# A change to a kernel

A Trainium2 kernel in raw Bass. Each change is traced through the code before it is run; then its result is given, and at the end why.

## The inputs

From the reference program:

~~~python
kernel_name = 'mk_macaron_d1_jaxref_r8_38d75e'
_drawn_inputs = setup_inputs
def setup_inputs(seed: int=0):
    np.random.seed(seed)
    _w = jnp.asarray
    def _L0_attn_setup():
        import jax, jax.numpy as jnp
        import numpy as np
        D_MODEL = 128
        Q_HEADS = 16
        KV_HEADS = 4
        HEAD_DIM = D_MODEL // Q_HEADS
        KV_DIM = HEAD_DIM * KV_HEADS
        GROUPS = Q_HEADS // KV_HEADS
        LN_EPS = 1e-05
        NEG_INF = -10000000000.0
        key = jax.random.key(seed)
        ks = jax.random.split(key, 6)
        b, n = (2, 256)
        def xavier(k, fan_in, fan_out):
            limit = np.sqrt(6.0 / (fan_in + fan_out)).astype(np.float32)
            return jax.random.uniform(k, (fan_in, fan_out), jnp.float32, -limit, limit)
        return {'x': jax.random.normal(ks[0], (b, n, D_MODEL), jnp.float32), 'Wq': xavier(ks[1], D_MODEL, D_MODEL), 'bq': jnp.zeros((D_MODEL,), jnp.float32), 'Wk': xavier(ks[2], D_MODEL, KV_DIM), 'bk': jnp.zeros((KV_DIM,), jnp.float32), 'Wv': xavier(ks[3], D_MODEL, KV_DIM), 'bv': jnp.zeros((KV_DIM,), jnp.float32), 'ln_g': jnp.ones((D_MODEL,), jnp.float32), 'ln_b': jnp.zeros((D_MODEL,), jnp.float32), 'Wo': xavier(ks[4], D_MODEL, D_MODEL), 'bo': jnp.zeros((D_MODEL,), jnp.float32)}
    _L0_attn_in = _L0_attn_setup()
    def _L0_ffn_setup():
        import jax, jax.numpy as jnp
        import numpy as np
        DIM = 128
        HIDDEN = 384
        SCALE = 1.0 / 127.0
        def _dequant(w_int, dtype):
            return w_int.astype(dtype) * jnp.asarray(SCALE, dtype)
        key = jax.random.key(seed)
        k_x, k_g, k_u, k_d = jax.random.split(key, 4)
        x = jax.random.normal(k_x, (4, 256, DIM), dtype=jnp.float32)
        w_gate = jax.random.randint(k_g, (HIDDEN, DIM), -127, 128, dtype=jnp.int32)
        w_up = jax.random.randint(k_u, (HIDDEN, DIM), -127, 128, dtype=jnp.int32)
        w_down = jax.random.randint(k_d, (DIM, HIDDEN), -127, 128, dtype=jnp.int32)
        return {'x': x, 'w_gate': w_gate, 'w_up': w_up, 'w_down': w_down}
    _L0_ffn_in = _L0_ffn_setup()
    _d = {'L0_attn_x': _L0_attn_in['x'], 'L0_attn_Wq': _L0_attn_in['Wq'], 'L0_attn_bq': _L0_attn_in['bq'], 'L0_attn_Wk': _L0_attn_in['Wk'], 'L0_attn_bk': _L0_attn_in['bk'], 'L0_attn_Wv': _L0_attn_in['Wv'], 'L0_attn_bv': _L0_attn_in['bv'], 'L0_attn_ln_g': _L0_attn_in['ln_g'], 'L0_attn_ln_b': _L0_attn_in['ln_b'], 'L0_attn_Wo': _L0_attn_in['Wo'], 'L0_attn_bo': _L0_attn_in['bo'], 'L0_ffn_w_gate': _L0_ffn_in['w_gate'], 'L0_ffn_w_up': _L0_ffn_in['w_up'], 'L0_ffn_w_down': _L0_ffn_in['w_down']}
    _x0 = _d['L0_attn_x']
    _d['L0_attn_x'] = jax.random.normal(jax.random.fold_in(jax.random.key(seed), 1), (8, 512, 128), dtype=_x0.dtype)
    del _x0
    return _d
def setup_inputs(seed=0):
    import zlib
    import numpy as np
    out = dict(_drawn_inputs(seed))
    spreads = {'L0_attn_bq': (0.0, 0.8),
     'L0_attn_bk': (0.0, 0.8),
     'L0_attn_bv': (0.0, 0.8),
     'L0_attn_ln_g': (1.0, 0.6),
     'L0_attn_ln_b': (0.0, 0.8),
     'L0_attn_bo': (0.0, 0.8)}
    factors = {'L0_attn_Wq': 8.0, 'L0_attn_Wk': 8.0, 'L0_attn_Wv': 8.0, 'L0_attn_Wo': 7.215}
    for name, (base, spread) in spreads.items():
        noise = np.random.default_rng([zlib.crc32(name.encode()), seed]).standard_normal(out[name].shape)
        drawn = base * np.exp(spread * noise) if base else spread * noise
        out[name] = jnp.asarray(drawn.astype(out[name].dtype))
    for name, factor in factors.items():
        out[name] = (out[name] * factor).astype(out[name].dtype)
    return out
~~~

## The kernel

This version passes the check below.

~~~python
from contextlib import ExitStack
import numpy as np
import concourse.bass as bass
from concourse import mybir
F32 = mybir.dt.float32
F16 = mybir.dt.float16
BF16 = mybir.dt.bfloat16
I32 = mybir.dt.int32
ALU = mybir.AluOpType
ACT = mybir.ActivationFunctionType
AX = mybir.AxisListType
P = 128
ENTRIES, TOKENS, D = 8, 512, 128
TILES = TOKENS // P
G, H, HD = 4, 4, 8
KB = 32
BLOCKS = TOKENS // KB
CHUNKS = 3
HIDDEN = CHUNKS * P
EPS = 1e-5
WSCALE = 2.0 ** -7
QSCALE = float(HD) ** -0.5
TANH_SCALE = 0.5 * 128.0 / 127.0
FFN_SCALE = 0.25 * (128.0 / 127.0) ** 3
MASKED = -1e30
PROBS_RING = 8
ADDED = 9
PACK = {}
_at = 0
for _name, _n in (("wqkv", G * P + 2 * P), ("wo", D), ("ln_b", P), ("bo", D),
                  ("bq", G), ("bk", 1), ("bv", 1), ("ln_g", 1), ("ident", P), ("mask_s", P), ("mask_t", P),
                  ("eye", KB), ("block", H * HD), ("low_q", 1), ("low_k", 1), ("neg_half", TILES), ("eps", TILES), ("minus_one", TILES), ("zero", 1)):
    PACK[_name] = (_at, _at + _n)
    _at += _n
PACKED = _at
SCORE_TILES = [(t, tuple(range(h, h + n))) for t in range(BLOCKS)
               for n in ((4 if t < 4 else 2 if t < 8 else 1),) for h in range(0, H, n)]
FIRST_HALF = sum(t < BLOCKS // 2 for t, _ in SCORE_TILES)
def spread(stage, pieces, start, end, cost=None):
    cost = cost or [1] * len(pieces)
    total, at, placed = sum(cost), 0, []
    for piece, c in zip(pieces, cost):
        placed.append((start + (end - start) * at / total, (stage,) + piece))
        at += c
    return placed
def timeline():
    placed = spread("S", [("keys", 0)] + [("queries", g) for g in range(G)] + [("values", 0)], *AT_PROJECTIONS)
    scores = spread("S", [("scores", s) for s in range(len(SCORE_TILES))], *AT_SCORES,
                    [KB * (t + 1) * len(heads) + 130 for t, heads in SCORE_TILES])
    placed += scores
    placed += [(scores[FIRST_HALF][0] - 1e-6, ("S", "maxima", 0)), (AT_SCORES[1], ("S", "maxima", 1))]
    probs = spread("P", [("probs", u) for u in range(BLOCKS)], *AT_PROBS,
                   [TOKENS - KB * u + 60 for u in range(BLOCKS)])
    placed += probs
    places = [at for at, _ in probs] + [AT_PROBS[1]] * 2
    placed += [(places[u + 1] + 1e-6, ("P", "mix", u)) for u in range(BLOCKS)]
    placed += [(at, ("B",) + piece) for at, piece in AT_BACK]
    placed += [(at, ("F",) + piece) for at, piece in AT_FRONT]
    return [item for _, item in sorted(placed, key=lambda x: x[0])]
AT_PROJECTIONS = (0.0, 0.07)
AT_SCORES = (0.11, 0.97)
AT_PROBS = (0.03, 0.95)
AT_BACK = [(0.04, ("sums", 0)), (0.10, ("turn_out", 0)), (0.14, ("stats", "inner")), (0.21, ("norm", "inner")),
           (0.24, ("turn", "inner")), (0.30, ("out_proj", 0)), (0.34, ("stats", "ln3")), (0.41, ("norm", "ln3")),
           (0.45, ("turn", "ln3")), (0.52, ("hidden", 0)), (0.55, ("gated", 0)),
           (0.60, ("hidden", 1)), (0.63, ("gated", 1)),
           (0.68, ("hidden", 2)), (0.71, ("gated", 2)), (0.85, ("down", 0))]
AT_FRONT = [(0.01, ("stats", "ln1")), (0.08, ("norm", "ln1")), (0.12, ("turn", "ln1")),
            (0.17, ("hidden", 0)), (0.20, ("gated", 0)),
            (0.26, ("hidden", 1)), (0.29, ("gated", 1)),
            (0.36, ("hidden", 2)), (0.39, ("gated", 2)), (0.55, ("down", 0)), (0.60, ("carry", 0)),
            (0.61, ("stats", "ln2")), (0.70, ("norm", "ln2")), (0.80, ("turn", "ln2"))]
def work_uses(item):
    stage, what, k = item
    n = {"keys": 1, "queries": 1, "values": 1, "scores": 1, "sums": 1, "turn_out": 2, "turn": 1,
         "hidden": 2, "down": 1, "out_proj": 1}.get(what, 0)
    return [(stage, what, k, j) for j in range(n)]
SCORE_BANKS, OTHER_BANKS = 2, 2
UP_ON_GPSIMD = (("F", 0), ("B", 0))
UPS = {stage: [k for s, k in UP_ON_GPSIMD if s == stage] for stage in "FB"}
WORK = SCORE_BANKS + OTHER_BANKS
ST_BANKS = 3
STAGES = "FSPB"
NORM_ON_SCALAR = ("ln1", "ln2", "inner", "ln3")
class Plan:
    def __init__(self, order):
        self.items = order
        uses = [u for item in order for u in work_uses(item)]
        scores = [u for u in uses if u[1] == "scores"]
        others = [u for u in uses if u[1] != "scores"]
        shift = others.index(LN2_TURN) if LN2_TURN in others else 0
        self.slot = {u: i % SCORE_BANKS for i, u in enumerate(scores)}
        self.slot.update({u: SCORE_BANKS + (i - shift) % OTHER_BANKS for i, u in enumerate(others)})
        self.fills, self.rank = [0] * WORK, {}
        for u in uses:
            self.fills[self.slot[u]] += 1
            self.rank[u] = self.fills[self.slot[u]]
LN2_TURN = ("F", "turn", "ln2", 0)
PLANS = {kind: Plan([item for item in timeline() if item[0] in kind]) for kind in ("F", "FS", "FSP", "FSPB", "SPB", "PB", "B")}
UNITS = [(u, g, n) for u in range(BLOCKS) for n in (1 if TOKENS - KB * u > 256 else 2 if TOKENS - KB * u >= 128 else 4,)
         for g in range(0, G, n)]
assert len(UNITS) % ST_BANKS == 0
UNITS_UPTO = [sum(1 for v, _, _ in UNITS if v <= u) for u in range(BLOCKS)]
class Step:
    LEAD = {"F": 2, "S": 1, "P": 0, "B": -1}
    def __init__(self, b, parity):
        self.b, self.parity = b, parity
        self.before = {stage: b + lead for stage, lead in self.LEAD.items()}
        self.stages = STAGES
        if isinstance(b, int):
            self.stages = self.kind(b)
            self.before = {stage: min(max(n, 0), ENTRIES) for stage, n in self.before.items()}
        self.plan = PLANS[self.stages]
    def kind(self, b):
        return "".join(stage for stage in STAGES if 0 <= b + self.LEAD[stage] < ENTRIES)
    def upto(self, stage, per, k):
        return self.before[stage] * per + k
    def slot(self, use):
        return self.plan.slot[use]
    def work(self, use):
        return self.work_before(self.slot(use)) + self.plan.rank[use]
    def work_before(self, slot):
        if isinstance(self.b, int):
            return sum(PLANS[self.kind(b)].fills[slot] for b in range(-2, self.b))
        full = PLANS[STAGES].fills[slot]
        return self.b * full + (sum(PLANS[self.kind(b)].fills[slot] for b in range(-2, 1)) - full)
def wait_for(eng, sem, value):
    if not isinstance(value, int) or value > 0:
        eng.wait_ge(sem, value)
def macaron(nc, x, packed, wgu, wd, out):
    x_v = x.rearrange("e (i p) d -> e p i d", p=P)
    out_v = out.rearrange("e (i p) d -> e p i d", p=P)
    with ExitStack() as ctx:
        def sb(name, shape, dt=F32):
            return ctx.enter_context(nc.sbuf_tensor(name, [P] + shape, dt))
        def sem(name):
            return ctx.enter_context(nc.semaphore(name))
        params = sb("params", [PACKED])
        def par(name):
            a, z = PACK[name]
            return params[:, a:z]
        wgu_i = sb("wgu_i", [2 * HIDDEN], I32)
        wd_i = sb("wd_i", [HIDDEN], I32)
        wgu_s = sb("wgu_s", [2 * HIDDEN], F16)
        wd_s = sb("wd_s", [HIDDEN])
        NQKV = G * P + 2 * P
        w_hi = sb("w_hi", [NQKV], F16)
        w_lo = sb("w_lo", [NQKV], F16)
        wo_g = sb("wo_g", [D])
        wo_hi = sb("wo_hi", [D], F16)
        wo_lo = sb("wo_lo", [D], F16)
        bo_all = sb("bo_all", [D])
        bq_s = sb("bq_s", [G])
        mask_s = sb("mask_s_b", [P], BF16)
        mask_t = sb("mask_t_b", [P], BF16)
        eye = sb("eye_b", [KB], BF16)
        ident = par("ident")
        WK, WV = G * P, G * P + P
        x_in = sb("x_in", [TILES, D])
        x_front = sb("x_front", [TILES, D])
        x_mid = sb("x_mid", [ENTRIES, TILES, D])
        x_att = sb("x_att", [TILES, D])
        y = sb("y", [TILES, D])
        ln = {}
        for name in ("ln1", "ln2", "inner", "ln3"):
            ln[name] = dict(
                bn=sb(f"{name}_bn", [TILES, 6]), mv=sb(f"{name}_mv", [TILES, 2]), rstd=sb(f"{name}_rstd", [TILES]),
                var=sb(f"{name}_var", [TILES]), s_var=sem(f"{name}_var_eps"),
                minus=sb(f"{name}_minus_rstd", [TILES]), s_minus=sem(f"{name}_minus_rstd_ready"),
                shift=sb(f"{name}_shift", [TILES]), s_shift=sem(f"{name}_shift_ready"),
                xn=sb(f"{name}_xn", [TILES, D]), hi=sb(f"{name}_hi", [TOKENS], F16), lo=sb(f"{name}_lo", [TOKENS], F16),
                s_bn=sem(f"{name}_tile_stats"), s_mv=sem(f"{name}_moments"), s_rstd=sem(f"{name}_rstd_ready"),
                s_xn=sem(f"{name}_normalised"), s_hi=sem(f"{name}_high_part"))
        gate = sb("gate", [1])
        attended = sb("attended", [TILES, D])
        ln["ln1"]["src"], ln["ln2"]["src"], ln["inner"]["src"], ln["ln3"]["src"] = x_in, x_front, attended, x_att
        ffn = {}
        for st in "FB":
            ffn[st] = dict(
                th=sb(f"{st}_th", [2, TOKENS]), h=sb(f"{st}_h", [CHUNKS, TOKENS]),
                up=sb(f"{st}_up", [CHUNKS, TOKENS]), s_h=sem(f"{st}_hidden_ready"),
                s_th=sem(f"{st}_tanh_ready"))
        q_hi = sb("q_hi", [2, TOKENS], F16)
        q_f = sb("q_f", [2, TOKENS])
        q_rows = sb("q_rows", [2, BLOCKS, G, KB], F16)
        k_rows = sb("k_rows", [TOKENS], F16)
        k_diag = sb("k_diag", [2, BLOCKS, H, KB], F16)
        v_turned = sb("v_turned", [TOKENS])
        v_diag = sb("v_diag", [2, BLOCKS, H * HD])
        m_all = sb("m_all", [2, H, 8])
        m_parts = sb("m_parts", [2, 2, KB], F16)
        m_turned = sb("m_turned", [2, 2, KB], F16)
        probs = sb("probs", [PROBS_RING, G, TOKENS])
        prob_sum = sb("prob_sum", [G, TOKENS])
        num_t = sb("num_t", [TOKENS])
        den_t = sb("den_t", [TOKENS])
        rden = sb("rden", [TILES * G * H])
        work = ctx.enter_context(nc.psum_tensor("work", [P, WORK, 512], F32))
        mix = ctx.enter_context(nc.psum_tensor("mix", [P, 512], F32))
        st_ps = ctx.enter_context(nc.psum_tensor("st_ps", [P, ST_BANKS, 512], F32))
        def bank(st, use):
            return work[:, st.slot(use), :]
        params_loaded, ints_loaded, x_loaded, y_free = sem("params_loaded"), sem("ints_loaded"), sem("x_loaded"), sem("y_free")
        weights_ready, wo_scaled, w_high, bias_product = sem("weights_ready"), sem("wo_scaled"), sem("w_high"), sem("bias_product")
        k_cleared = sem("k_diag_cleared")
        filled = [sem(f"work{s}_filled") for s in range(WORK)]
        drained = [sem(f"work{s}_drained") for s in range(WORK)]
        q_high, q_done, k_done, k_placed = sem("q_high"), sem("q_rows_ready"), sem("k_rows_ready"), sem("k_diag_ready")
        v_done = sem("v_diag_ready")
        m_high, m_split, m_turn, m_in_rows = sem("m_high"), sem("m_split"), sem("m_turned_ready"), sem("m_in_q_rows")
        st_filled, exp_done, mix_done, sum_done = sem("st_filled"), sem("exp_done"), sem("mix_done"), sem("prob_sum_done")
        num_out = sem("num_out")
        x_mid_done = sem("x_mid_done")
        SETUP = 9
        block = ctx.enter_context(nc.Block())
        def run(eng, piece):
            for b in range(-2, 1):
                step(eng, piece, Step(b, b % 2))
            with eng.Fori(1, 4, 2) as b:
                step(eng, piece, Step(b, 1))
                step(eng, piece, Step(b + 1, 0))
            for b in range(5, ENTRIES + 1):
                step(eng, piece, Step(b, b % 2))
        def st_tile(st, e, n, w):
            return st_ps[:, e % ST_BANKS, 0:n * w].rearrange("p (j w) -> p j w", w=w)
        def step(eng, piece, st):
            for item in st.plan.items:
                piece(st, *item)
        def wait_drained(eng, st, use):
            eng.wait_ge(drained[st.slot(use)], st.work(use))
        def wait_filled(eng, st, use):
            eng.wait_ge(filled[st.slot(use)], st.work(use))
        def entry(t, e):
            return t[:, e] if isinstance(e, int) else t[:, bass.ds(e, 1)].rearrange("p e i d -> p (e i) d")
        @block.sync
        def _(sp):
            sp.dma_start(x_in[:, :, :], x_v[0]).then_inc(x_loaded, 16)
            sp.dma_start(params[:, :], packed).then_inc(params_loaded, 16)
            sp.dma_start(wgu_i[:, :], wgu).then_inc(ints_loaded, 16)
            sp.dma_start(wd_i[:, :], wd).then_inc(ints_loaded, 16)
            def piece(st, stage, what, k):
                if (stage, what) == ("F", "down") and (not isinstance(st.b, int) or st.b + 3 < ENTRIES):
                    wait_drained(sp, st, (stage, what, k, 0))
                    sp.dma_start(x_in[:, :, :], x_v[bass.ds(st.b + 3, 1)].rearrange("a p i d -> p (a i) d")
                                 ).then_inc(x_loaded, 16)
                if what == "maxima":
                    sp.wait_ge(m_turn, st.upto("S", 2, k + 1))
                    for g in range(G):
                        for part in range(2):
                            row = 3 * HD + part
                            sp.dma_start(
                                q_rows[row:row + 3 * KB + 1:KB, 1 - st.parity, 8 * k:8 * k + 8, g, :],
                                m_turned[KB * g:KB * g + KB, k, part, :]).then_inc(m_in_rows, 16)
                if (stage, what) == ("B", "down"):
                    wait_drained(sp, st, (stage, what, k, 0))
                    sp.dma_start(out_v[bass.ds(st.b - 1, 1)].rearrange("a p i d -> p (a i) d"), y[:, :, :]
                                 ).then_inc(y_free, 16)
            run(sp, piece)
            sp.wait_ge(y_free, 16 + 16 * ENTRIES)
        @block.tensor
        def _(pe):
            mm = nc.tensor.matmul
            pe.wait_ge(params_loaded, 16)
            mm(mix[:, 0:D], par("ln_b"), par("wo"), start=True, stop=True).then_inc(bias_product, 1)
            pe.wait_ge(weights_ready, SETUP)
            pe.wait_ge(k_cleared, 1)
            def begin(st, use, after=None):
                if after and st.slot(after) != st.slot(use):
                    wait_drained(pe, st, after)
                wait_for(pe, drained[st.slot(use)], st.work(use) - 1)
                return bank(st, use)
            def turn_tiles(st, use, src, after=None):
                ps = begin(st, use, after)
                for i in range(TILES):
                    last = nc.tensor.transpose(ps[:, P * i:P * i + P], src[:, P * i:P * i + P], ident)
                last.then_inc(filled[st.slot(use)], 1)
            def three_passes(ps, w_a, w_b, x_a, x_b, start):
                mm(ps, w_a, x_a, start=start, stop=False, skip_group_check=True)
                mm(ps, w_a, x_b, start=False, stop=False, skip_group_check=True)
                return mm(ps, w_b, x_a, start=False, stop=True, skip_group_check=True)
            def piece(st, stage, what, k):
                uses = work_uses((stage, what, k))
                if what in ("keys", "queries", "values"):
                    x2 = ln["ln2"]
                    a = {"keys": WK, "queries": P * k, "values": WV}[what]
                    if what == "keys":
                        s = PLANS["FSPB"].slot[LN2_TURN]
                        if st.slot(uses[0]) != s:
                            pe.wait_ge(drained[s], st.work_before(s))
                    ps = begin(st, uses[0])
                    three_passes(ps, w_hi[:, a:a + P], w_lo[:, a:a + P], x2["hi"][:, :], x2["lo"][:, :], True
                                 ).then_inc(filled[st.slot(uses[0])], 1)
                elif what == "scores":
                    t, heads = SCORE_TILES[k]
                    n = KB * (t + 1)
                    if k == 0:
                        pe.wait_ge(q_done, st.upto("S", G, G))
                        pe.wait_ge(k_placed, st.upto("S", 1, 1))
                    ps = begin(st, uses[0])
                    for j, h in enumerate(heads):
                        mm(ps[:, n * j:n * j + n], q_rows[:, 1 - st.parity, t, :, :], k_diag[:, 1 - st.parity, 0:t + 1, h, :],
                           start=(j == 0), stop=False, skip_group_check=True)
                    diag = ps[:, 0:n * len(heads)].rearrange("p (j n) -> p j n", n=n)[:, :, n - KB:n]
                    mm(diag, mask_s[:, :], eye[:, :].unsqueeze(1).to_broadcast([P, len(heads), KB]),
                       start=False, stop=True, skip_group_check=True).then_inc(filled[st.slot(uses[0])], 1)
                elif what == "probs":
                    if k == 0:
                        pe.wait_ge(m_in_rows, st.upto("P", 2 * 2 * G * 16, 2 * 2 * G * 16))
                    w = TOKENS - KB * k
                    for e, (u, g, n) in enumerate(UNITS):
                        if u != k:
                            continue
                        wait_for(pe, exp_done, st.upto("P", len(UNITS), e + 1 - ST_BANKS))
                        o = st_tile(st, e, n, w)
                        for j in range(n):
                            mm(o[:, j, :], k_diag[:, st.parity, u, :, :], q_rows[:, st.parity, u:BLOCKS, g + j, :],
                               start=(j == 0), stop=False, skip_group_check=True)
                        mm(o[:, :, 0:KB], mask_t[:, :], eye[:, :].unsqueeze(1).to_broadcast([P, n, KB]),
                           start=False, stop=True, skip_group_check=True).then_inc(st_filled, 1)
                elif what == "mix":
                    w = TOKENS - KB * k
                    pe.wait_ge(exp_done, st.upto("P", len(UNITS), UNITS_UPTO[k]))
                    if k == 0:
                        pe.wait_ge(v_done, st.upto("P", 1, 1))
                        wait_for(pe, num_out, st.upto("P", 1, 0))
                    for g in range(G):
                        last = mm(mix[KB * g:KB * g + KB, KB * k:TOKENS], v_diag[:, st.parity, k, :], probs[:, k % PROBS_RING, g, 0:w],
                                  start=(k == 0), stop=(k == BLOCKS - 1), skip_group_check=True)
                    last.then_inc(mix_done, 1)
                elif what == "sums":
                    pe.wait_ge(sum_done, st.upto("B", ADDED, ADDED))
                    ps = begin(st, uses[0])
                    for g in range(G):
                        mm(ps[KB * g:KB * g + KB, :], par("block"), prob_sum[:, g, :], start=True, stop=False,
                           skip_group_check=True)
                    for u in range(ADDED, BLOCKS):
                        for g in range(G):
                            last = mm(ps[KB * g:KB * g + KB, KB * u:TOKENS], par("block"),
                                      probs[:, u % PROBS_RING, g, 0:TOKENS - KB * u], start=False, stop=(u == BLOCKS - 1),
                                      skip_group_check=True)
                    last.then_inc(filled[st.slot(uses[0])], 1)
                elif what == "turn_out":
                    pe.wait_ge(num_out, st.upto("B", 1, 1))
                    turn_tiles(st, uses[0], num_t)
                    turn_tiles(st, uses[1], den_t, after=("B", "sums", 0, 0))
                elif what == "turn":
                    L = ln[k]
                    pe.wait_ge(L["s_xn"], st.upto(stage, 1, 1))
                    turn_tiles(st, uses[0], L["xn"][:, :, :].rearrange("p i d -> p (i d)"))
                elif what == "hidden":
                    L, F = ln["ln1" if stage == "F" else "ln3"], ffn[stage]
                    for j in range(2):
                        ps = begin(st, uses[j], (stage, "turn", "ln1" if stage == "F" else "ln3", 0) if k == j == 0 else None)
                        w = wgu_s[:, HIDDEN * j + P * k:HIDDEN * j + P * k + P]
                        mm(ps, w, L["hi"][:, :], start=True, stop=False)
                        mm(ps, w, L["lo"][:, :], start=False, stop=True).then_inc(filled[st.slot(uses[j])], 1)
                elif what == "down":
                    F = ffn[stage]
                    n, after = len(UPS[stage]), None
                    if n:
                        pe.wait_ge(F["s_h"], st.upto(stage, n, n))
                    if n < CHUNKS:
                        k_last = max(c for c in range(CHUNKS) if c not in UPS[stage])
                        after = (stage, "hidden", k_last, 1)
                    ps = begin(st, uses[0], after)
                    for i in range(TILES):
                        for c in range(CHUNKS):
                            last = mm(ps[:, P * i:P * i + P], F["h"][:, c, P * i:P * i + P], wd_s[:, P * c:P * c + P],
                                      start=(i == 0 and c == 0), stop=(c == CHUNKS - 1), skip_group_check=True)
                    last.then_inc(filled[st.slot(uses[0])], 1)
                elif what == "out_proj":
                    L = ln["inner"]
                    ps = begin(st, uses[0], after=("B", "turn", "inner", 0))
                    for i in range(TILES):
                        o, t = ps[:, P * i:P * i + P], slice(P * i, P * i + P)
                        mm(o, L["hi"][:, t], wo_hi[:, :], start=(i == 0), stop=False, skip_group_check=True)
                        mm(o, L["hi"][:, t], wo_lo[:, :], start=False, stop=False, skip_group_check=True)
                        last = mm(o, L["lo"][:, t], wo_hi[:, :], start=False, stop=True, skip_group_check=True)
                    last.then_inc(filled[st.slot(uses[0])], 1)
            run(pe, piece)
        @block.scalar
        def _(act):
            activate = nc.scalar.activation
            act.wait_ge(weights_ready, SETUP)
            def piece(st, stage, what, k):
                uses = work_uses((stage, what, k))
                if what in ("keys", "queries"):
                    if what == "keys":
                        i, scale, bias = 0, 1.0, par("bk")
                        wait_for(act, q_done, st.upto("S", G, 0))
                    else:
                        i, scale, bias = (k + 1) % 2, QSCALE, bq_s[:, k:k + 1]
                        if k == 1:
                            act.wait_ge(k_done, st.upto("S", 1, 1))
                        elif k > 1:
                            act.wait_ge(q_done, st.upto("S", G, k - 1))
                    wait_filled(act, st, uses[0])
                    activate(q_hi[:, i, :], bank(st, uses[0]), ACT.Identity, bias=bias, scale=scale).then_inc(q_high, 1)
                    activate(q_f[:, i, :], bank(st, uses[0]), ACT.Identity, bias=bias, scale=scale
                             ).then_inc(drained[st.slot(uses[0])], 1)
                elif what == "values":
                    wait_filled(act, st, uses[0])
                    activate(v_turned[:, :], bank(st, uses[0]), ACT.Identity, bias=par("bv")).then_inc(drained[st.slot(uses[0])], 1)
                elif what == "probs":
                    w = TOKENS - KB * k
                    wait_for(act, mix_done, st.upto("P", BLOCKS, k + 1 - PROBS_RING))
                    if k >= PROBS_RING:
                        act.wait_ge(sum_done, st.upto("P", ADDED, min(max(k + 1 - PROBS_RING, 2), ADDED)))
                    elif k == 0:
                        wait_for(act, sum_done, st.upto("P", ADDED, 0))
                    for e, (u, g, n) in enumerate(UNITS):
                        if u != k:
                            continue
                        act.wait_ge(st_filled, st.upto("P", len(UNITS), e + 1))
                        activate(probs[:, k % PROBS_RING, g:g + n, 0:w], st_tile(st, e, n, w), ACT.Exp
                                 ).then_inc(exp_done, 1)
                elif what == "norm" and k in NORM_ON_SCALAR:
                    L = ln[k]
                    act.wait_ge(L["s_shift"], st.upto(stage, 1, 1))
                    for i in range(TILES):
                        last = activate(L["xn"][:, i, :], L["src"][:, i, :], ACT.Identity, bias=L["shift"][:, i:i + 1],
                                        scale=L["rstd"][:, i:i + 1])
                    last.then_inc(L["s_xn"], 1)
                elif what == "sums":
                    act.wait_ge(mix_done, st.upto("B", BLOCKS, BLOCKS))
                    nc.scalar.copy(num_t[:, :], mix[:, :]).then_inc(num_out, 1)
                    wait_filled(act, st, uses[0])
                    nc.scalar.copy(den_t[:, :], bank(st, uses[0])).then_inc(drained[st.slot(uses[0])], 1)
                elif what == "turn":
                    wait_filled(act, st, uses[0])
                    nc.scalar.copy(ln[k]["hi"][:, :], bank(st, uses[0])).then_inc(ln[k]["s_hi"], 1)
                elif what == "hidden":
                    F = ffn[stage]
                    wait_filled(act, st, uses[0])
                    activate(F["th"][:, k % 2, :], bank(st, uses[0]), ACT.Tanh, scale=TANH_SCALE).then_inc(F["s_th"], 1)
                    if (stage, k) in UP_ON_GPSIMD:
                        wait_filled(act, st, uses[1])
                        nc.scalar.copy(F["up"][:, k, :], bank(st, uses[1])).then_inc(drained[st.slot(uses[1])], 1)
            run(act, piece)
        @block.vector
        def _(dve):
            v = nc.vector
            dve.wait_ge(params_loaded, 16)
            v.tensor_copy(w_hi[:, :], par("wqkv")).then_inc(w_high, 1)
            v.tensor_scalar(wo_g[:, :], par("wo"), par("ln_g"), None, ALU.mult).then_inc(wo_scaled, 1)
            v.tensor_copy(mask_s[:, :], par("mask_s")).then_inc(weights_ready, 1)
            v.tensor_copy(mask_t[:, :], par("mask_t")).then_inc(weights_ready, 1)
            v.tensor_copy(eye[:, :], par("eye")).then_inc(weights_ready, 1)
            v.tensor_scalar(bq_s[:, :], par("bq"), QSCALE, None, ALU.mult).then_inc(weights_ready, 1)
            dve.wait_ge(w_high, 1)
            v.tensor_tensor(w_lo[:, :], par("wqkv"), w_hi[:, :], ALU.subtract).then_inc(weights_ready, 1)
            dve.wait_ge(wo_scaled, 1)
            v.tensor_copy(wo_hi[:, :], wo_g[:, :]).then_inc(w_high, 1)
            dve.wait_ge(w_high, 2)
            v.tensor_tensor(wo_lo[:, :], wo_g[:, :], wo_hi[:, :], ALU.subtract).then_inc(weights_ready, 1)
            dve.wait_ge(bias_product, 1)
            v.tensor_tensor(bo_all[:, :], mix[:, 0:D], par("bo"), ALU.add).then_inc(weights_ready, 1)
            dve.wait_ge(ints_loaded, 32)
            v.tensor_scalar(wgu_s[:, :], wgu_i[:, :], WSCALE, None, ALU.mult).then_inc(weights_ready, 1)
            v.tensor_scalar(wd_s[:, :], wd_i[:, :], WSCALE, None, ALU.mult).then_inc(weights_ready, 1)
            dve.wait_ge(weights_ready, SETUP)
            dve.wait_ge(k_cleared, 1)
            def piece(st, stage, what, k):
                uses = work_uses((stage, what, k))
                if what in ("keys", "queries"):
                    wait_drained(dve, st, uses[0])
                    i = 0 if what == "keys" else (k + 1) % 2
                    o, low, s = ((k_rows[:, :].rearrange("p (u c) -> p u c", c=KB), par("low_k"), k_done)
                                 if what == "keys" else (q_rows[:, 1 - st.parity, :, k, :], par("low_q"), q_done))
                    v.scalar_tensor_tensor(out=o, in0=q_hi[:, i, :].rearrange("p (u c) -> p u c", c=KB), scalar=low,
                                           in1=q_f[:, i, :].rearrange("p (u c) -> p u c", c=KB),
                                           op0=ALU.mult, op1=ALU.add).then_inc(s, 1)
                if what == "keys":
                    dve.wait_ge(k_done, st.upto("S", 1, 1))
                    for h in range(H):
                        r = slice(KB * h, KB * h + KB)
                        last = v.tensor_copy(k_diag[r, 1 - st.parity, :, h, :], k_rows[r, :].rearrange("p (u c) -> p u c", c=KB))
                    last.then_inc(k_placed, 1)
                elif what == "values":
                    wait_drained(dve, st, uses[0])
                    v.transpose(v_diag[:, 1 - st.parity, :, :].rearrange("p u c -> p (u c)"), v_turned[:, :]).then_inc(v_done, 1)
                elif what == "scores":
                    t, heads = SCORE_TILES[k]
                    n, nh = KB * (t + 1), len(heads)
                    wait_filled(dve, st, uses[0])
                    v.tensor_reduce(m_all[:, t // 8, heads[0]:heads[0] + nh, t % 8],
                                    bank(st, uses[0])[:, 0:n * nh].rearrange("p (j n) -> p j n", n=n), AX.X, ALU.max
                                    ).then_inc(drained[st.slot(uses[0])], 1)
                elif what == "maxima":
                    last_tile = (FIRST_HALF if k == 0 else len(SCORE_TILES)) - 1
                    wait_drained(dve, st, ("S", "scores", last_tile, 0))
                    m = m_all[:, k, :, :].rearrange("p h t -> p (h t)")
                    v.tensor_copy(m_parts[:, k, 0, :], m).then_inc(m_high, 1)
                    dve.wait_ge(m_high, st.upto("S", 2, k + 1))
                    v.tensor_tensor(m_parts[:, k, 1, :], m, m_parts[:, k, 0, :], ALU.subtract).then_inc(m_split, 1)
                    dve.wait_ge(m_split, st.upto("S", 2, k + 1))
                    wait_for(dve, m_in_rows, st.upto("S", 4 * G * 16, 0))
                    v.transpose(m_turned[:, k, :, :].rearrange("p a c -> p (a c)"),
                                m_parts[:, k, :, :].rearrange("p a c -> p (a c)")).then_inc(m_turn, 1)
                elif what == "turn_out":
                    wait_filled(dve, st, uses[1])
                    v.reciprocal(rden[:, :], bank(st, uses[1]).rearrange("p (c d) -> p c d", d=HD)[:, :, 0]
                                 ).then_inc(drained[st.slot(uses[1])], 1)
                    wait_drained(dve, st, uses[1])
                    v.tensor_tensor(attended[:, :, :].rearrange("p i (c d) -> p (i c) d", d=HD),
                                    bank(st, uses[0]).rearrange("p (c d) -> p c d", d=HD),
                                    rden[:, :].unsqueeze(2).to_broadcast([P, TILES * G * H, HD]), ALU.mult
                                    ).then_inc(drained[st.slot(uses[0])], 1)
                elif what == "stats":
                    L = ln[k]
                    if k == "ln1":
                        dve.wait_ge(x_loaded, st.upto("F", 16, 16))
                    else:
                        wait_drained(dve, st, {"ln2": ("F", "down", 0, 0), "inner": ("B", "turn_out", 0, 0),
                                               "ln3": ("B", "out_proj", 0, 0)}[k])
                    for i in range(TILES):
                        v.bn_stats(L["bn"][:, i, :], L["src"][:, i, :]).then_inc(L["s_bn"], 1)
                    dve.wait_ge(L["s_bn"], st.upto(stage, TILES, TILES))
                    v.memset(gate[:, :], 0.0)
                    for i in range(TILES):
                        v.bn_aggr(L["mv"][:, i, :], L["bn"][:, i, :]).then_inc(L["s_mv"], 1)
                elif what == "norm" and k not in NORM_ON_SCALAR:
                    L = ln[k]
                    dve.wait_ge(L["s_rstd"], st.upto(stage, 1, 1))
                    for i in range(TILES):
                        last = v.tensor_scalar(L["xn"][:, i, :], L["src"][:, i, :], L["mv"][:, i, 0:1], L["rstd"][:, i:i + 1],
                                               ALU.subtract, ALU.mult)
                    last.then_inc(L["s_xn"], 1)
                elif what == "turn":
                    L = ln[k]
                    dve.wait_ge(L["s_hi"], st.upto(stage, 1, 1))
                    v.tensor_tensor(L["lo"][:, :], bank(st, uses[0]), L["hi"][:, :], ALU.subtract
                                    ).then_inc(drained[st.slot(uses[0])], 1)
                elif what == "gated":
                    uses = work_uses((stage, "hidden", k))
                    F = ffn[stage]
                    dve.wait_ge(F["s_th"], st.upto(stage, CHUNKS, k + 1))
                    v.scalar_tensor_tensor(out=F["h"][:, k, :], in0=F["th"][:, k % 2, :], scalar=1.0, in1=bank(st, uses[0]),
                                           op0=ALU.add, op1=ALU.mult).then_inc(drained[st.slot(uses[0])], 1)
                    if (stage, k) not in UP_ON_GPSIMD:
                        wait_filled(dve, st, uses[1])
                        wait_drained(dve, st, uses[0])
                        v.tensor_tensor(F["h"][:, k, :], F["h"][:, k, :], bank(st, uses[1]), ALU.mult
                                        ).then_inc(drained[st.slot(uses[1])], 1)
                elif what == "down":
                    wait_filled(dve, st, uses[0])
                    if stage == "B":
                        dve.wait_ge(y_free, 16 + st.upto("B", 16, 0))
                    else:
                        wait_for(dve, x_mid_done, st.upto("F", 1, 0))
                    o, res = (x_front, x_in) if stage == "F" else (y, x_att)
                    v.scalar_tensor_tensor(out=flat(o), in0=bank(st, uses[0]), scalar=FFN_SCALE, in1=flat(res),
                                           op0=ALU.mult, op1=ALU.add).then_inc(drained[st.slot(uses[0])], 1)
                elif what == "out_proj":
                    wait_filled(dve, st, uses[0])
                    dve.wait_ge(x_mid_done, st.upto("B", 1, 1))
                    v.tensor_tensor(x_att[:, :, :], bank(st, uses[0]).rearrange("p (i d) -> p i d", d=D), entry(x_mid, st.b - 1),
                                    ALU.add).then_inc(drained[st.slot(uses[0])], 1)
            def flat(t):
                return t[:, :, :].rearrange("p i d -> p (i d)")
            run(dve, piece)
        @block.gpsimd
        def _(pool):
            g_ = nc.gpsimd
            g_.memset(k_diag[:, :, :, :, :], 0.0).then_inc(k_cleared, 1)
            g_.memset(y[:, 0, 0:1], 0.0).then_inc(y_free, 16)
            pool.wait_ge(weights_ready, SETUP)
            def piece(st, stage, what, k):
                uses = work_uses((stage, what, k))
                if what == "mix" and k < ADDED:
                    w = TOKENS - KB * k
                    pool.wait_ge(exp_done, st.upto("P", len(UNITS), UNITS_UPTO[k]))
                    e = probs[:, k % PROBS_RING, :, 0:w]
                    if k == 0:
                        if "B" in st.stages:
                            wait_filled(pool, st, ("B", "sums", 0, 0))
                        g_.tensor_tensor(prob_sum[:, :, 0:KB], e[:, :, 0:KB],
                                         par("zero").unsqueeze(2).to_broadcast([P, G, KB]), ALU.add).then_inc(sum_done, 1)
                    elif k == 1:
                        g_.tensor_tensor(prob_sum[:, :, KB:TOKENS], probs[:, 0, :, KB:TOKENS], e, ALU.add).then_inc(sum_done, 1)
                    else:
                        pool.wait_ge(sum_done, st.upto("P", ADDED, k))
                        o = prob_sum[:, :, KB * k:TOKENS]
                        g_.tensor_tensor(o, o, e, ALU.add).then_inc(sum_done, 1)
                elif what == "stats":
                    L = ln[k]
                    pool.wait_ge(L["s_mv"], st.upto(stage, TILES, TILES))
                    g_.tensor_tensor(L["var"][:, :], L["mv"][:, :, 1], par("eps"), ALU.add).then_inc(L["s_var"], 1)
                    pool.wait_ge(L["s_var"], st.upto(stage, 1, 1))
                    g_.tensor_tensor(L["rstd"][:, :], L["var"][:, :], par("neg_half"), ALU.pow).then_inc(L["s_rstd"], 1)
                    if k in NORM_ON_SCALAR:
                        pool.wait_ge(L["s_rstd"], st.upto(stage, 1, 1))
                        g_.tensor_tensor(L["minus"][:, :], L["rstd"][:, :], par("minus_one"), ALU.mult).then_inc(L["s_minus"], 1)
                        pool.wait_ge(L["s_minus"], st.upto(stage, 1, 1))
                        g_.tensor_tensor(L["shift"][:, :], L["mv"][:, :, 0], L["minus"][:, :], ALU.mult).then_inc(L["s_shift"], 1)
                elif what == "gated" and (stage, k) in UP_ON_GPSIMD:
                    F = ffn[stage]
                    for j in range(2):
                        wait_drained(pool, st, (stage, "hidden", k, j))
                    g_.tensor_tensor(F["h"][:, k, :], F["h"][:, k, :], F["up"][:, k, :], ALU.mult
                                     ).then_inc(F["s_h"], 1)
                elif what == "carry":
                    wait_drained(pool, st, ("F", "down", 0, 0))
                    g_.tensor_tensor(entry(x_mid, st.b + 2), x_front[:, :, :],
                                     bo_all[:, :].unsqueeze(1).to_broadcast([P, TILES, D]), ALU.add).then_inc(x_mid_done, 1)
            run(pool, piece)
    return nc
def layout(inputs):
    f = {n[len("L0_attn_"):]: np.asarray(a) for n, a in inputs.items() if n.startswith("L0_attn_")}
    one = np.float32
    def rows(w, keep):
        o = np.zeros(w.shape[:-2] + (H, 4, HD), one)
        for slot in range(3):
            o[..., slot, :] = w
        return o.reshape(keep + (-1,))
    wq, wk = rows(f["Wq"].reshape(D, G, H, HD), (D,)), rows(f["Wk"].reshape(D, H, HD), (D,))
    bq = rows(f["bq"].reshape(G, H, HD), (G,)).T
    wv, bv = np.zeros((D, H, H, HD), one), np.zeros((H, H, HD), one)
    for h in range(H):
        wv[:, h, h], bv[h, h] = f["Wv"][:, HD * h:HD * h + HD], f["bv"][HD * h:HD * h + HD]
    bk = rows(f["bk"].reshape(H, HD), ())
    bk = bk.reshape(H, 4, HD)
    bk[:, 3, 0:2] = -1.0
    row = np.arange(P)
    slot = (row // HD) % 4
    a, k = np.arange(P)[:, None], np.arange(P)[None, :] % KB
    cols = {
        "wqkv": np.concatenate([wq, wk, wv.reshape(D, P)], 1), "wo": f["Wo"], "ln_b": np.repeat(f["ln_b"][:, None], P, 1),
        "bo": np.repeat(f["bo"][None], P, 0), "bv": bv.reshape(P, 1), "bq": bq, "bk": bk.reshape(P, 1),
        "ln_g": f["ln_g"][:, None], "ident": np.eye(P, dtype=one),
        "mask_s": np.where((a < KB) & (a > k), one(MASKED), one(0)),
        "mask_t": np.where((a < KB) & (a < k), one(MASKED), one(0)),
        "eye": np.eye(P, KB, dtype=one), "block": (row[:, None] // KB == np.arange(H * HD)[None] // HD).astype(one),
        "low_q": np.where(slot == 2, one(-1), one(0))[:, None], "low_k": np.where(slot == 1, one(-1), one(0))[:, None],
        "neg_half": np.full((P, TILES), -0.5, one), "eps": np.full((P, TILES), EPS, one),
        "minus_one": np.full((P, TILES), -1, one), "zero": np.zeros((P, 1), one),
    }
    packed = np.empty((P, PACKED), one)
    for name, (lo, hi) in PACK.items():
        packed[:, lo:hi] = cols[name]
    wg, wu, wd = (np.asarray(inputs["L0_ffn_" + n]) for n in ("w_gate", "w_up", "w_down"))
    wgu = np.ascontiguousarray(np.concatenate([wg, wu], 0).T)
    wd = np.ascontiguousarray(wd.T.reshape(CHUNKS, P, D).transpose(1, 0, 2).reshape(P, HIDDEN))
    return np.ascontiguousarray(f["x"]), packed, wgu, wd
def kernel(**inputs):
    import concourse.bacc as bacc
    from concourse.bass_utils import run_bass_kernel_spmd
    nc = bacc.Bacc("TRN2", target_bir_lowering=False, num_devices=1)
    arrays, args = {}, []
    for name, a in zip(("x", "packed", "wgu", "wd"), layout(inputs)):
        arrays[name] = a
        args.append(nc.dram_tensor(name, a.shape, mybir.dt.from_np(a.dtype), kind="ExternalInput").ap())
    out = nc.dram_tensor("out", (ENTRIES, TOKENS, D), F32, kind="ExternalOutput").ap()
    macaron(nc, *args, out)
    r = run_bass_kernel_spmd(nc, [arrays], core_ids=[0])
    return r.results[0]["out"]
~~~

## The check

Each version is built for the chip and then run in the instruction-level simulator with its race detector on. The run must end, and the outputs must be finite and agree with the reference within bounds. A version can fail by a data race, a semaphore race, a deadlock, NaN or inf, wrong values, a read of memory that it has not written, or a refusal by the build. The simulator fills memory that was never written with NaN and refuses most reads of bytes that still belong to an earlier tile. The race detector takes semaphore waits and drains, with what follows from them, as order. Queue order serves between TensorE's matmuls and transposes, except in the row-tile case below; on another engine it does not order a compute instruction's write after an earlier compute instruction's read, whatever the distance. It also counts as data races, when nothing orders them, two engines on one PSUM bank and 32-partition quadrant, reads included; two matmuls from different row tiles of one tiling mode into one bank and quadrant; and two Pool instructions in which different Q7 cores both read or both write the same 16 partitions, the cores being counted from each operand's start partition. A wait on an engine's compute instruction covers its earlier compute instructions. Most reads of SBUF or PSUM bytes last written under another tensor's name are refused, padding included.

## Change 1, to the kernel above

~~~diff
--- before.py
+++ after.py
@@ -17,6 +17,7 @@
 BLOCKS = TOKENS // KB
 CHUNKS = 3
 HIDDEN = CHUNKS * P
+LAST_CHUNK = CHUNKS - 1
 EPS = 1e-5
 WSCALE = 2.0 ** -7
 QSCALE = float(HD) ** -0.5
@@ -60,20 +61,22 @@
 AT_PROJECTIONS = (0.0, 0.07)
 AT_SCORES = (0.11, 0.97)
 AT_PROBS = (0.03, 0.95)
-AT_BACK = [(0.04, ("sums", 0)), (0.10, ("turn_out", 0)), (0.14, ("stats", "inner")), (0.21, ("norm", "inner")),
+AT_BACK = [(0.04, ("sums", 0)), (0.0401, ("sums", 1)), (0.10, ("turn_out", 0)), (0.14, ("stats", "inner")), (0.21, ("norm", "inner")),
            (0.24, ("turn", "inner")), (0.30, ("out_proj", 0)), (0.34, ("stats", "ln3")), (0.41, ("norm", "ln3")),
            (0.45, ("turn", "ln3")), (0.52, ("hidden", 0)), (0.55, ("gated", 0)),
            (0.60, ("hidden", 1)), (0.63, ("gated", 1)),
-           (0.68, ("hidden", 2)), (0.71, ("gated", 2)), (0.85, ("down", 0))]
+           (0.68, ("hidden", 2)), (0.71, ("gated", 2)), (0.85, ("down", 0)), (0.8501, ("down", 1)), (0.8502, ("down", 2))]
 AT_FRONT = [(0.01, ("stats", "ln1")), (0.08, ("norm", "ln1")), (0.12, ("turn", "ln1")),
             (0.17, ("hidden", 0)), (0.20, ("gated", 0)),
             (0.26, ("hidden", 1)), (0.29, ("gated", 1)),
-            (0.36, ("hidden", 2)), (0.39, ("gated", 2)), (0.55, ("down", 0)), (0.60, ("carry", 0)),
+            (0.36, ("hidden", 2)), (0.39, ("gated", 2)), (0.55, ("down", 0)), (0.5501, ("down", 1)), (0.5502, ("down", 2)), (0.60, ("carry", 0)),
             (0.61, ("stats", "ln2")), (0.70, ("norm", "ln2")), (0.80, ("turn", "ln2"))]
 def work_uses(item):
     stage, what, k = item
     n = {"keys": 1, "queries": 1, "values": 1, "scores": 1, "sums": 1, "turn_out": 2, "turn": 1,
          "hidden": 2, "down": 1, "out_proj": 1}.get(what, 0)
+    if what in ("sums", "down") and k > 0:
+        n = 0
     return [(stage, what, k, j) for j in range(n)]
 SCORE_BANKS, OTHER_BANKS = 2, 2
 UP_ON_GPSIMD = (("F", 0), ("B", 0))
@@ -239,8 +242,8 @@
             sp.dma_start(wgu_i[:, :], wgu).then_inc(ints_loaded, 16)
             sp.dma_start(wd_i[:, :], wd).then_inc(ints_loaded, 16)
             def piece(st, stage, what, k):
-                if (stage, what) == ("F", "down") and (not isinstance(st.b, int) or st.b + 3 < ENTRIES):
-                    wait_drained(sp, st, (stage, what, k, 0))
+                if (stage, what, k) == ("F", "down", LAST_CHUNK) and (not isinstance(st.b, int) or st.b + 3 < ENTRIES):
+                    wait_drained(sp, st, (stage, what, 0, 0))
                     sp.dma_start(x_in[:, :, :], x_v[bass.ds(st.b + 3, 1)].rearrange("a p i d -> p (a i) d")
                                  ).then_inc(x_loaded, 16)
                 if what == "maxima":
@@ -251,8 +254,8 @@
                             sp.dma_start(
                                 q_rows[row:row + 3 * KB + 1:KB, 1 - st.parity, 8 * k:8 * k + 8, g, :],
                                 m_turned[KB * g:KB * g + KB, k, part, :]).then_inc(m_in_rows, 16)
-                if (stage, what) == ("B", "down"):
-                    wait_drained(sp, st, (stage, what, k, 0))
+                if (stage, what, k) == ("B", "down", LAST_CHUNK):
+                    wait_drained(sp, st, (stage, what, 0, 0))
                     sp.dma_start(out_v[bass.ds(st.b - 1, 1)].rearrange("a p i d -> p (a i) d"), y[:, :, :]
                                  ).then_inc(y_free, 16)
             run(sp, piece)
@@ -328,17 +331,18 @@
                                   start=(k == 0), stop=(k == BLOCKS - 1), skip_group_check=True)
                     last.then_inc(mix_done, 1)
                 elif what == "sums":
-                    pe.wait_ge(sum_done, st.upto("B", ADDED, ADDED))
-                    ps = begin(st, uses[0])
-                    for g in range(G):
-                        mm(ps[KB * g:KB * g + KB, :], par("block"), prob_sum[:, g, :], start=True, stop=False,
-                           skip_group_check=True)
-                    for u in range(ADDED, BLOCKS):
+                    use = (stage, what, 0, 0)
+                    if k == 0:
+                        pe.wait_ge(sum_done, st.upto("B", ADDED, ADDED))
+                        begin(st, use)
+                    ps = bank(st, use)
+                    for u in [None] if k == 0 else range(ADDED, BLOCKS):
                         for g in range(G):
-                            last = mm(ps[KB * g:KB * g + KB, KB * u:TOKENS], par("block"),
-                                      probs[:, u % PROBS_RING, g, 0:TOKENS - KB * u], start=False, stop=(u == BLOCKS - 1),
-                                      skip_group_check=True)
-                    last.then_inc(filled[st.slot(uses[0])], 1)
+                            o, e = ((ps[KB * g:KB * g + KB, :], prob_sum[:, g, :]) if k == 0 else
+                                    (ps[KB * g:KB * g + KB, KB * u:TOKENS], probs[:, u % PROBS_RING, g, 0:TOKENS - KB * u]))
+                            last = mm(o, par("block"), e, start=(k == 0), stop=(u == BLOCKS - 1), skip_group_check=True)
+                    if k == 1:
+                        last.then_inc(filled[st.slot(use)], 1)
                 elif what == "turn_out":
                     pe.wait_ge(num_out, st.upto("B", 1, 1))
                     turn_tiles(st, uses[0], num_t)
@@ -356,18 +360,20 @@
                         mm(ps, w, L["lo"][:, :], start=False, stop=True).then_inc(filled[st.slot(uses[j])], 1)
                 elif what == "down":
                     F = ffn[stage]
-                    n, after = len(UPS[stage]), None
-                    if n:
-                        pe.wait_ge(F["s_h"], st.upto(stage, n, n))
-                    if n < CHUNKS:
-                        k_last = max(c for c in range(CHUNKS) if c not in UPS[stage])
-                        after = (stage, "hidden", k_last, 1)
-                    ps = begin(st, uses[0], after)
+                    use, after = (stage, what, 0, 0), None
+                    if k in UPS[stage]:
+                        pe.wait_ge(F["s_h"], st.upto(stage, len(UPS[stage]), UPS[stage].index(k) + 1))
+                    else:
+                        after = (stage, "hidden", k, 1)
+                    if k == 0:
+                        begin(st, use, after)
+                    elif after:
+                        wait_drained(pe, st, after)
                     for i in range(TILES):
-                        for c in range(CHUNKS):
-                            last = mm(ps[:, P * i:P * i + P], F["h"][:, c, P * i:P * i + P], wd_s[:, P * c:P * c + P],
-                                      start=(i == 0 and c == 0), stop=(c == CHUNKS - 1), skip_group_check=True)
-                    last.then_inc(filled[st.slot(uses[0])], 1)
+                        last = mm(bank(st, use)[:, P * i:P * i + P], F["h"][:, k, P * i:P * i + P], wd_s[:, P * k:P * k + P],
+                                  start=(i == 0 and k == 0), stop=(k == LAST_CHUNK), skip_group_check=True)
+                    if k == LAST_CHUNK:
+                        last.then_inc(filled[st.slot(use)], 1)
                 elif what == "out_proj":
                     L = ln["inner"]
                     ps = begin(st, uses[0], after=("B", "turn", "inner", 0))
@@ -422,10 +428,13 @@
                                         scale=L["rstd"][:, i:i + 1])
                     last.then_inc(L["s_xn"], 1)
                 elif what == "sums":
-                    act.wait_ge(mix_done, st.upto("B", BLOCKS, BLOCKS))
-                    nc.scalar.copy(num_t[:, :], mix[:, :]).then_inc(num_out, 1)
-                    wait_filled(act, st, uses[0])
-                    nc.scalar.copy(den_t[:, :], bank(st, uses[0])).then_inc(drained[st.slot(uses[0])], 1)
+                    if k == 0:
+                        act.wait_ge(mix_done, st.upto("B", BLOCKS, BLOCKS))
+                        nc.scalar.copy(num_t[:, :], mix[:, :]).then_inc(num_out, 1)
+                    else:
+                        use = (stage, what, 0, 0)
+                        wait_filled(act, st, use)
+                        nc.scalar.copy(den_t[:, :], bank(st, use)).then_inc(drained[st.slot(use)], 1)
                 elif what == "turn":
                     wait_filled(act, st, uses[0])
                     nc.scalar.copy(ln[k]["hi"][:, :], bank(st, uses[0])).then_inc(ln[k]["s_hi"], 1)
@@ -542,7 +551,8 @@
                         wait_drained(dve, st, uses[0])
                         v.tensor_tensor(F["h"][:, k, :], F["h"][:, k, :], bank(st, uses[1]), ALU.mult
                                         ).then_inc(drained[st.slot(uses[1])], 1)
-                elif what == "down":
+                elif what == "down" and k == LAST_CHUNK:
+                    uses = [(stage, what, 0, 0)]
                     wait_filled(dve, st, uses[0])
                     if stage == "B":
                         dve.wait_ge(y_free, 16 + st.upto("B", 16, 0))
~~~

### Trace

1. Hunks in order.
 - `LAST_CHUNK = 2` is added.
 - `AT_BACK` gains `("sums", 1)` at 0.0401 and `("down", 1)`, `("down", 2)` at 0.8501 and 0.8502. `AT_FRONT` gains `("down", 1)` and `("down", 2)` at 0.5501 and 0.5502.
 - `work_uses` gives no uses to sums or down with k > 0.
 - Sync: both `down` branches now run at `LAST_CHUNK` and wait on use (stage, down, 0, 0).
 - PE sums: k = 0 does `prob_sum`, k = 1 does `probs` blocks 9 to 15 and increments `filled`.
 - PE down: one chunk per item, with a wait per chunk.
 - ACT sums: k = 0 copies `mix` to `num_t`, k = 1 copies the bank to `den_t`.
 - DVE down: runs at k = 2 only, with `uses` rebound.

2. Bank plan. Does any use move to another slot or rank? `Plan` lists uses in item order. Sums 0 and down 0 keep their places (0.04, 0.85, 0.55), and the new items return an empty list. The list of "others", `shift`, `fills` and `rank` are therefore unchanged, and so are `work_before` and the keys wait. At 0.55 the tie between B gated 0 and F down 0 is kept by the stable sort, with the B items placed first as before.

3. What can fall between the split items? Projections sit at 0, 0.0117, 0.0233, 0.035, 0.0467 and 0.0583. Probs 0 is at 0.03 and probs 1 at 0.03 + 0.92·572/5312 = 0.129. Nothing lies in 0.04 to 0.0401. In 0.55 to 0.5502 and 0.85 to 0.8502 no other F or B item with a use appears. At most a scores, maxima, probs or mix item could land there. Those write the score banks (slots 0, 1), `st_ps` or `mix`, while down is in slot 2 or 3. No foreign `start=True` reaches the open bank.

4. PE down, accumulation. For k = 0, i = 0 the start flag clears the has_written bits of the bank over all four quadrants (128 output partitions). The Trainium skill's PSUM page says later matmuls without the flag overwrite where the bit is clear and add where it is set. So k = 0, i = 1..3 overwrite; k = 1 and k = 2 add to all four column ranges 0..127, 128..255, 256..383 and 384..511. Each element still gets c = 0, 1, 2 in that order. `filled` rises once, on k = 2, i = 3, which matches one rank per use.

5. PE down, input waits. `UPS` is [0] for F and for B.
 - k = 0: `pe.wait_ge(F["s_h"], st.upto(stage, 1, 0 + 1))`, the GpSimd product for chunk 0, one increment per entry. Then `begin(st, use, None)` waits for `drained` ≥ work − 1, so the bank's earlier reader is done.
 - k = 1: `wait_drained(pe, st, (stage, "hidden", 1, 1))`, raised by the DVE `tensor_tensor` into `F["h"][:, 1]`.
 - k = 2: the same with hidden (2, 1).
 The old code waited only on hidden (2, 1) before everything. Could chunk 0 or 1 now be read early? Each chunk has its own final writer's signal in front of it. If hidden (k, 1) shares down's slot, its rank is below down's, and the wait value is its own cumulative rank; no increment of down's own is needed.

6. Can those waits be unmeetable, or be met by another increment? F gated 1 and 2 stand at 0.29 and 0.39, before 0.55; B gated at 0.63 and 0.71, before 0.85. DVE reaches them without needing any of the down items that wait on them. A slot's next fill requires the previous drain, so increments of one `drained` semaphore come in rank order and a threshold names one use. That closes both questions.

7. DVE and sync for down. For k = 0 and 1 the DVE branch condition is false and the last `elif` needs out_proj, so nothing is issued. At k = 2, `wait_filled` uses (stage, down, 0, 0), a key that exists in `plan.slot`; the drain increments the same slot. Sync at k = 2 waits that drain before reloading `x_in` or storing `y`, one DMA per entry. Counts on `x_loaded` and `y_free` stay 16 per entry. Carry (0.60) and stats ln2 (0.61) follow and name use k = 0.

8. Is overwriting `h` in the next entry still ordered after the down reads? Next gated waits `s_th`, ACT's tanh waited `filled` of hidden, and PE issued hidden after down. The skill's TensorE page states matmuls complete in program order, so that chain covers the k = 2 reads.

9. PE sums. At k = 0, `sum_done` ≥ its full count of 9 per entry, then `begin`. The list `[None]` gives one trip; the conditional expression evaluates only the first tuple, so `KB * u` with None is never formed. Four start matmuls hit partitions 32g, one quadrant each, so no group clears another's bits. At k = 1, u = 9..15 (ring slots 1..7), 28 matmuls without start add over columns 32u to 511. The last, u = 15, g = 3, increments `filled` once, as before. The `exp_done` order for those probabilities comes from mix items of the previous trip on the same queue, which waited `UNITS_UPTO`.

10. ACT sums. k = 0 waits `mix_done` and raises `num_out`; k = 1 waits `filled` and copies to `den_t`. The two are adjacent in the item order, so the ACT stream is identical. Probs 1, which rewrites ring slot 1, is at 0.129 and still follows the filled wait. GpSimd's mix 0 wait on (B, sums, 0, 0) refers to a semaphore value raised after both parts, so `prob_sum` is not overwritten while being read. ACT raises `num_out` before blocking, so mix 0 on PE cannot form a cycle.

11. Edge steps. b = −2 uses plan "F", b = 8 uses "B". Items are filtered by stage, so all three down parts or both sums parts appear together. Inside `Fori`, thresholds are still `b` times a constant plus an offset.

12. Weighing. No fault was met. The riskiest new access is the early chunk 0 down matmul into a bank before chunk 2 is gated; `wait_for(pe, drained[st.slot(use)], st.work(use) - 1)` closes the bank and the `s_h` wait closes the operand. The forecast is that the version passes.

Verdict before the run: it passes the check (chance of passing: 96 in 100).

### Result

The version passed the check.

## Why change 1 passed

A near version deadlocked:

~~~text
DeadlockException: Deadlock detected!
simulate(): machine quiescent with 15 timeline(s) still parked — deadlock:
  Core 0: PE waits for ACT, ACT waits for PE.
  The program has branches, so an instruction said to be still to come may never run.
  Core 0: PE is stuck at I-1432 (Matmult, kernel.py:359): work2_drained (Sem151) is 30 and must be >= 31. ACT I-4284 (Activation, kernel.py:405) adds 1 on each pass of its loop, and ACT is stuck in that loop at I-4490; 65 more instructions would add to it.
[cut]
~~~

From that version to this one:

~~~diff
--- before.py
+++ after.py
@@ -62,13 +62,13 @@
 AT_SCORES = (0.11, 0.97)
 AT_PROBS = (0.03, 0.95)
-AT_BACK = [(0.04, ("sums", 0)), (0.045, ("sums", 1)), (0.10, ("turn_out", 0)), (0.14, ("stats", "inner")), (0.21, ("norm", "inner")),
+AT_BACK = [(0.04, ("sums", 0)), (0.0401, ("sums", 1)), (0.10, ("turn_out", 0)), (0.14, ("stats", "inner")), (0.21, ("norm", "inner")),
            (0.24, ("turn", "inner")), (0.30, ("out_proj", 0)), (0.34, ("stats", "ln3")), (0.41, ("norm", "ln3")),
            (0.45, ("turn", "ln3")), (0.52, ("hidden", 0)), (0.55, ("gated", 0)),
            (0.60, ("hidden", 1)), (0.63, ("gated", 1)),
-           (0.68, ("hidden", 2)), (0.71, ("gated", 2)), (0.8, ("down", 0)), (0.83, ("down", 1)), (0.85, ("down", 2))]
+           (0.68, ("hidden", 2)), (0.71, ("gated", 2)), (0.85, ("down", 0)), (0.8501, ("down", 1)), (0.8502, ("down", 2))]
 AT_FRONT = [(0.01, ("stats", "ln1")), (0.08, ("norm", "ln1")), (0.12, ("turn", "ln1")),
             (0.17, ("hidden", 0)), (0.20, ("gated", 0)),
             (0.26, ("hidden", 1)), (0.29, ("gated", 1)),
-            (0.36, ("hidden", 2)), (0.39, ("gated", 2)), (0.48, ("down", 0)), (0.5, ("down", 1)), (0.55, ("down", 2)), (0.60, ("carry", 0)),
+            (0.36, ("hidden", 2)), (0.39, ("gated", 2)), (0.55, ("down", 0)), (0.5501, ("down", 1)), (0.5502, ("down", 2)), (0.60, ("carry", 0)),
             (0.61, ("stats", "ln2")), (0.70, ("norm", "ln2")), (0.80, ("turn", "ln2"))]
 def work_uses(item):
~~~

The danger lies between the parts of a split `down`. The bank opened at `("down", 0)` is signalled `filled` only under `if k == LAST_CHUNK`, so any PE item between them that needs the same bank blocks PE on itself.

The line that keeps this right is `(0.55, ("down", 0)), (0.5501, ("down", 1)), (0.5502, ("down", 2))`. `B` `("hidden", 0)` at 0.52 comes before all three parts and `("hidden", 1)` at 0.60 after them.

The near version had 0.48, 0.5 and 0.55, with 0.52 inside. Counting its non-score uses in the `FSPB` plan from 0, `F` down is 19 and `B` hidden 0 is 20 and 21. The `shift` is 27, so 19 and 21 both take slot 2, as ranks 10 and 11. The earlier steps fill slot 2 5 + 8 + 8 = 21 times. Hidden (0, 1) therefore needs 31 drains, and the 31st is the one for `F` down, which needs PE's own later `("down", 2)`.

The message shows exactly that: `work2_drained` is 30 and must be >= 31. The ACT instruction it names is only one adder to that semaphore; by this count the missing adder is the DVE `down`. The rule comes from the code (`begin` and queue order).

On a chip. No chip run of this version is shown, and a pass in the simulator leaves that open.

The trace in hindsight. The forecast was right. Step 3 decided it: nothing with a use lies between the parts. It drew from this only that no foreign `start=True` reaches the open bank. The hazard that the near run shows, PE waiting for a drain that its own later part must cause, is not named; the same fact closes it.

Step 5 is false in "The old code waited only on hidden (2, 1) before everything": the old code also had `pe.wait_ge(F["s_h"], st.upto(stage, n, n))` with n = 1. The new waits it lists are correct.

The recounted 0.129, ring slots 1 to 7, 28 matmuls and 9 `sum_done` increments hold. The pass settles the per-chunk waits and the two-part sums for the simulator only.

To carry over. When an accumulation is split into scheduled items that signal only on the last one, list every item the timeline puts between the first and last part on the same engine, and check that none takes the open bank's next turn.
